# Earlier start for the score-maximum ring and the recurrence's first gates: tile-list boundary, ring shares, image-key placement and first-gate position moved

A Trainium2 kernel in raw Bass, reviewed for correctness before it was run.

## The reference

~~~python
import numpy as np
import jax
import jax.numpy as jnp
def _softmax(x, axis=-1):
    return jax.nn.softmax(x, axis=axis)
def _gelu(x):
    return jax.nn.gelu(x, approximate=True)
def _silu(x):
    return jax.nn.silu(x)
def _sigmoid(x):
    return jax.nn.sigmoid(x)
def _layernorm(x, axis=-1, eps=1e-05):
    m = jnp.mean(x, axis=axis, keepdims=True)
    v = jnp.var(x, axis=axis, keepdims=True)
    return (x - m) / jnp.sqrt(v + eps)
def _scatter_add(tgt, idx, src, axis=0):
    return tgt.at[idx].add(src)
def _segment_sum(src, seg, n):
    return jax.ops.segment_sum(src, seg, n)
kernel_name = 'mk_cond_resid_d2_seqx_r4_db304c'
def setup_inputs(seed: int=0):
    np.random.seed(seed)
    _w = jnp.asarray
    def _rec_inputs():
        import jax
        import jax.numpy as jnp
        _rk = jax.random.key(seed)
        x = -0.0002919 + 1 * jax.random.normal(jax.random.fold_in(_rk, 1), (8, 256, 256), jnp.float32)
        _lenS = 256 - jax.random.randint(jax.random.fold_in(_rk, 7), (8,), 0, max(1, 256 // 4) + 1, jnp.int32)
        _lenS2 = 256 - jax.random.randint(jax.random.fold_in(_rk, 8), (8,), 0, max(1, 256 // 4) + 1, jnp.int32)
        cond_1024 = 0.0061147 + 1.02565 * jax.random.normal(jax.random.fold_in(_rk, 11), (8, 256), jnp.float32)
        _validS = jnp.arange(256)[None, :] < _lenS[:, None]
        _validS2 = jnp.arange(256)[None, :] < _lenS2[:, None]
        _causal = jnp.tril(jnp.ones((256, 256), dtype=bool))
        mask_Bx1x1xS_ff0 = jnp.where(jnp.ones((8, 1, 1, 256), dtype=bool), 0.0, -1000000000.0).astype(jnp.float32)
        return (x, cond_1024, mask_Bx1x1xS_ff0)
    x, cond_1024, mask_Bx1x1xS_ff0 = _rec_inputs()
    def _L0_cond_setup():
        import jax, jax.numpy as jnp
        import numpy as np
        EMBED = 256
        HEADS = 16
        HDIM = EMBED // HEADS
        MASK_OUT = -10000.0
        def _split_heads(t):
            B, T, _ = t.shape
            return t.reshape(B, T, HEADS, HDIM).transpose(0, 2, 1, 3)
        key = jax.random.key(seed)
        ks = jax.random.split(key, 12)
        B, S = (4, 1023)
        scale = 0.02
        return {'word_hidden_states': jax.random.normal(ks[0], (B, S, EMBED), jnp.float32), 'image_hidden_states': jax.random.normal(ks[1], (B, EMBED), jnp.float32), 'attention_mask': jnp.zeros((B, 1, 1, S), jnp.float32), 'c_attn_w': jax.random.normal(ks[2], (EMBED, 3 * EMBED), jnp.float32) * scale, 'c_attn_b': jnp.zeros((3 * EMBED,), jnp.float32), 'c_proj_w': jax.random.normal(ks[3], (EMBED, EMBED), jnp.float32) * scale, 'c_proj_b': jnp.zeros((EMBED,), jnp.float32), 'uk_w': jax.random.normal(ks[4], (EMBED, EMBED), jnp.float32) * scale, 'uk_b': jnp.zeros((EMBED,), jnp.float32), 'uv_w': jax.random.normal(ks[5], (EMBED, EMBED), jnp.float32) * scale, 'uv_b': jnp.zeros((EMBED,), jnp.float32)}
    _L0_cond_all = _L0_cond_setup()
    _L0_cond_in = {k: v for k, v in _L0_cond_all.items() if k in ('c_attn_w', 'c_attn_b', 'c_proj_w', 'c_proj_b', 'uk_w', 'uk_b', 'uv_w', 'uv_b')}
    del _L0_cond_all
    def _L1_cond_setup():
        import jax, jax.numpy as jnp
        import numpy as np
        LATENT = 256
        key = jax.random.key(seed)
        k1, k2, k3, k4 = jax.random.split(key, 4)
        B, T, D = (64, 128, LATENT)
        h_t = jax.random.normal(k1, (B, D), dtype=jnp.float32)
        z = jax.random.normal(k2, (B, T, D), dtype=jnp.float32)
        bound = 1.0 / np.sqrt(2 * D)
        W = jax.random.uniform(k3, (D, 2 * D), minval=-bound, maxval=bound, dtype=jnp.float32)
        b = jax.random.uniform(k4, (D,), minval=-bound, maxval=bound, dtype=jnp.float32)
        alpha = jnp.full((D,), 0.1, dtype=jnp.float32)
        return {'h_t': h_t, 'z': z, 'W': W, 'b': b, 'alpha': alpha}
    _L1_cond_all = _L1_cond_setup()
    _L1_cond_in = {k: v for k, v in _L1_cond_all.items() if k in ('W', 'b', 'alpha')}
    del _L1_cond_all
    return {'x': x, 'cond_1024': cond_1024, 'mask_Bx1x1xS_ff0': mask_Bx1x1xS_ff0, 'L0_cond_c_attn_w': _L0_cond_in['c_attn_w'], 'L0_cond_c_attn_b': _L0_cond_in['c_attn_b'], 'L0_cond_c_proj_w': _L0_cond_in['c_proj_w'], 'L0_cond_c_proj_b': _L0_cond_in['c_proj_b'], 'L0_cond_uk_w': _L0_cond_in['uk_w'], 'L0_cond_uk_b': _L0_cond_in['uk_b'], 'L0_cond_uv_w': _L0_cond_in['uv_w'], 'L0_cond_uv_b': _L0_cond_in['uv_b'], 'L1_cond_W': _L1_cond_in['W'], 'L1_cond_b': _L1_cond_in['b'], 'L1_cond_alpha': _L1_cond_in['alpha']}
def reference(x, cond_1024, mask_Bx1x1xS_ff0, L0_cond_c_attn_w, L0_cond_c_attn_b, L0_cond_c_proj_w, L0_cond_c_proj_b, L0_cond_uk_w, L0_cond_uk_b, L0_cond_uv_w, L0_cond_uv_b, L1_cond_W, L1_cond_b, L1_cond_alpha):
    import jax
    import jax.numpy as jnp
    def _L0_cond_ref(word_hidden_states, image_hidden_states, attention_mask, c_attn_w, c_attn_b, c_proj_w, c_proj_b, uk_w, uk_b, uv_w, uv_b):
        import jax, jax.numpy as jnp
        import numpy as np
        EMBED = 256
        HEADS = 16
        HDIM = EMBED // HEADS
        MASK_OUT = -10000.0
        def _split_heads(t):
            B, T, _ = t.shape
            return t.reshape(B, T, HEADS, HDIM).transpose(0, 2, 1, 3)
        B, S, _ = word_hidden_states.shape
        qkv = word_hidden_states @ c_attn_w + c_attn_b
        q_word, k_word, v_word = jnp.split(qkv, 3, axis=-1)
        img = image_hidden_states[:, None, :]
        k_img = img @ uk_w.T + uk_b
        v_img = img @ uv_w.T + uv_b
        k = jnp.concatenate([k_img, k_word], axis=1)
        v = jnp.concatenate([v_img, v_word], axis=1)
        q = _split_heads(q_word)
        k = _split_heads(k)
        v = _split_heads(v)
        scores = jnp.einsum('bhqd,bhkd->bhqk', q, k) / jnp.sqrt(jnp.float32(HDIM))
        qi = jnp.arange(S)[:, None]
        kj = jnp.arange(S + 1)[None, :]
        causal = kj <= qi + 1
        scores = jnp.where(causal[None, None], scores, jnp.float32(MASK_OUT))
        zero_col = jnp.zeros(attention_mask.shape[:-1] + (1,), attention_mask.dtype)
        mask = jnp.concatenate([zero_col, attention_mask], axis=-1)
        scores = scores + mask
        attn = jax.nn.softmax(scores, axis=-1)
        out = jnp.einsum('bhqk,bhkd->bhqd', attn, v)
        out = out.transpose(0, 2, 1, 3).reshape(B, S, EMBED)
        out = out @ c_proj_w + c_proj_b
        return out
    def _L1_cond_ref(h_t, z, W, b, alpha):
        import jax, jax.numpy as jnp
        import numpy as np
        LATENT = 256
        D = h_t.shape[-1]
        Wh = W[:, :D]
        Wz = W[:, D:]
        leak = 1.0 - alpha
        def step(h, z_t):
            gate = jax.nn.sigmoid(h @ Wh.T + z_t @ Wz.T + b)
            h_new = jnp.tanh(h * leak + gate * z_t)
            return (h_new, h_new)
        _, hs = jax.lax.scan(step, h_t, jnp.swapaxes(z, 0, 1))
        return jnp.swapaxes(hs, 0, 1)
    x = x + _L0_cond_ref(x, cond_1024, mask_Bx1x1xS_ff0, L0_cond_c_attn_w, L0_cond_c_attn_b, L0_cond_c_proj_w, L0_cond_c_proj_b, L0_cond_uk_w, L0_cond_uk_b, L0_cond_uv_w, L0_cond_uv_b)
    x = x + _L1_cond_ref(cond_1024, x, L1_cond_W, L1_cond_b, L1_cond_alpha)
    return x
_drawn_inputs = setup_inputs
def setup_inputs(seed=0):
    import zlib
    import numpy as np
    out = dict(_drawn_inputs(seed))
    spreads = {'L0_cond_c_attn_b': (0.0, 0.1),
     'L0_cond_c_proj_b': (0.0, 0.1),
     'L0_cond_uk_b': (0.0, 0.8),
     'L0_cond_uv_b': (0.0, 0.8),
     'L1_cond_alpha': (0.10000000149011612, 0.6)}
    factors = {'L0_cond_c_attn_w': 2.855, 'L0_cond_uk_w': 8.0, 'L0_cond_uv_w': 8.0, 'L1_cond_b': 8.0}
    for name, (base, spread) in spreads.items():
        noise = np.random.default_rng([zlib.crc32(name.encode()), seed]).standard_normal(out[name].shape)
        drawn = base * np.exp(spread * noise) if base else spread * noise
        out[name] = jnp.asarray(drawn.astype(out[name].dtype))
    for name, factor in factors.items():
        out[name] = (out[name] * factor).astype(out[name].dtype)
    return out
~~~

## The kernel before

This version passed the check below.

Parts that the change does not touch are left out, as marked.

~~~python
import concourse.bass as bass
from concourse import mybir
from contextlib import ExitStack
F32 = mybir.dt.float32
BF16 = mybir.dt.bfloat16
F16 = mybir.dt.float16
I32 = mybir.dt.int32
ALU = mybir.AluOpType
ACT = mybir.ActivationFunctionType
AX_X = mybir.AxisListType.X
P = 128
HIDDEN_SCORE = -30000.0
PAIRS = [(0, 0), (0, 1), (1, 0), (1, 1), (0, 2), (2, 0)]
def build(nc, x, cond, mask, attn_w, attn_b, proj_w, proj_b, uk_w, uk_b, uv_w, uv_b, rec_w, rec_b, alpha, out):
    B, S, E = x.shape
    H, D = 16, 16
    EC = E // P
    TB = S // P
    G = H // 4
    HALF = B // 2
    NQ = HALF * P
    SLOTS = len(PAIRS) * D
    MASK0, SHIFT0, ROWS = SLOTS, SLOTS + 3, SLOTS + 6
    STEP = EC * B
    GS = 16
    NG = S // GS
    KP = P + 1
    QUARTERS = TB * 2
    QT = S // QUARTERS
    DUOS = QUARTERS * HALF
    UNITS = DUOS * G
    UNITS_0 = UNITS // 2
    EARLY = 3
    FIRST = (HALF + EARLY) * G
    VD = D + 1
    ctx = ExitStack()
    with ctx:
        def sb(name, shape, dt=F32):
            return ctx.enter_context(nc.sbuf_tensor(name, shape, dt))
        def sem(name):
            return ctx.enter_context(nc.semaphore(name))
        def dram(name, shape, dt):
            return nc.dram_tensor(name, shape, dt, kind="Internal").ap()
        xin = sb("xin", [P, TB, B, E])
        region = sb("region", [P, 15 * NQ])
        def view(first, count, pattern=None, **sizes):
            v = region[:, first * NQ:(first + count) * NQ]
            return v.rearrange(pattern, **sizes) if pattern else v
# ... lines 49 to 93 left out
        mask_parts = sb("mask_parts", [B, 3, TB, KP], BF16)
        Kst = sb("Kst", [P, TB, H, B * KP], BF16)
        Qst = sb("Qst", [P, 2, H, NQ], BF16)
        Qbuf = [Qst[:, 0], Qst[:, 1], xin[:].rearrange("p t b e -> p (t b e)").bitcast(BF16).rearrange(
            "p (h n) -> p h n", h=H)]
        Kimg = sb("Kimg", [P, H, B], BF16)
        Vimg = sb("Vimg", [P, G, B])
        Vflat = sb("V", [P, TB * B * H * VD + 32 - VD])
        V = Vflat[:, 0:TB * B * H * VD].rearrange("p (t b h d) -> p t b h d", t=TB, b=B, h=H)
        row_max = sb("row_max", [P, 2, H * HALF])
        shift = sb("shift", [H * HALF, P])
        shift_rest = sb("shift_rest", [H * HALF, P])
        shift_parts = sb("shift_parts", [H * HALF, 3, P], BF16)
        whT = sb("whT", [P, EC, E])
        wzT = sb("wzT", [P, EC, E])
        att_inv = sb("att_inv", [P, 512])
# ... lines 110 to 115 left out
        b_gate_rows = sb("b_gate_rows", [EC, P])
        sel_gate = sb("sel_gate", [EC, GS * STEP])
        leak = sb("leak", [P, EC])
        zq = w_rec[:].rearrange("p c e -> p (c e)").rearrange("p (a t c i) -> p a t c i", a=2, t=GS, i=2)
        Hf = sb("Hf", [P, 2 * GS, STEP])
        ones_rows = Hf[0:3, 0:GS].rearrange("p t c -> p (t c)").bitcast(BF16)
        H1 = sb("H1", [P, 2, STEP], F16)
        H2 = sb("H2", [P, 2, STEP], F16)
        gate = sb("gate", [P, 2, STEP, 2])
        def psum(name, shape):
            return ctx.enter_context(nc.psum_tensor(name, shape, F32))
        pG = psum("pG", [P, 2, 512])
        pS = psum("pS", [P, 2, 512])
        pP = psum("pP", [P, 512])
        pI = psum("pI", [P, 512])
        pV = psum("pV", [P, 512])
        pA = psum("pA", [P, 512])
        arg = pA[:, 0:4 * STEP].rearrange("p (a c i) -> p a c i", a=2, i=2)
        scr = {"k": dram("scr_k", [3, E, TB, B * KP], BF16), "q": dram("scr_q", [3, E, TB, B * P], BF16)}
        scr_img = dram("scr_img", [3, E, B], BF16)
        scr_den = dram("scr_den", [2, 4, 512], F32)
        scr_inv = dram("scr_inv", [2, 4, 512], F32)
        scr_mask = dram("scr_mask", [3, TB, B * KP], BF16)
        names = """in_x0a in_x0b in_x1 in_cond in_uk in_attn in_small in_uv in_rec in_mask in_proj consts
            tile_full act_tiles dve_tiles kq_hi kq_mid kq_rest kq_low kq_stored0 kq_stored1
            img_hi img_rest_s img_mid img_low img_stored img_stacked img_placed
            mask_p mask_stored mask_stacked ones_k ones_q ones_q2
            stack_k0 stack_k1 stack_k2 stack_k3 stack_q0 stack_q1 stack_q2 stack_q3
            ring_full ring_read shift_step shift_sent
            score_full prob_ready pv_full img_full_s img_prob raw_ready den_stored den_sent den_inverted inv_stored inv_spread att_ready proj_full z_ready
            wh_split bias_ready b_scaled h0_ready top_step w_scaled zq_ready y_ready seeded gate_sum gate_ready h_hi h_full h_low
            q_ready arg_ready yt_full yt_copied out_sent0 out_sent1""".split()
        s = {n: sem(n) for n in names}
        CONSTS = 22
        block = ctx.enter_context(nc.Block())
        def x_tiles(tb):
            return [("x", (tb, k, hf), "act") for hf in range(2) for k in range(EC)]
        def kq_tiles(kind, tb):
            return [(kind, (tb, m, hf), "act") for hf in range(2) for m in range(EC)]
        def v_tiles(tb):
            return [("v", (tb, b), "dve") for b in range(0, B, 2)]
        TILES_A = (x_tiles(0) + [("cond", (), "act")] + kq_tiles("k", 0) + kq_tiles("q", 0)
                   + [("uk", (), "act"), ("kimg", (), "act"), ("uv", (), "act"), ("vimg", (), "dve")]
                   + v_tiles(0) + x_tiles(1) + kq_tiles("k", 1) + kq_tiles("q", 1))
        TILES_B = v_tiles(1) + [("wh", (), "act"), ("wz", (), "act"), ("bg", (), "act")]
        TILES = TILES_A + TILES_B
        BANKS = 4
        def bank(n):
            return [pS[:, 0, :], pS[:, 1, :], pP[:], pI[:]][n % BANKS]
        def tiles_done(engine, n):
            return sum(t[2] == engine for t in TILES[:n + 1])
        def wait_tile_empty(eng, n):
            who = TILES[n][2]
            eng.wait_ge(s[f"{who}_tiles"], tiles_done(who, n))
        def tile_at(kind, where=None):
            return next(n for n, t in enumerate(TILES) if t[0] == kind and (where is None or t[1] == where))
        SPLITS = [t for t in TILES if t[0] in "kq"]
        SPLIT_OF = {n: i for i, n in enumerate(n for n, t in enumerate(TILES) if t[0] in "kq")}
        def wait_stored(eng, n):
            eng.wait_ge(s[f"kq_stored{n % 2}"], 16 * (n // 2 + 1))
        RING = []
        for w in range(QUARTERS):
            nh = (4, 2, 2, 1)[w]
            RING += [("max", w, duo, h, nh) for duo in range(HALF) for h in range(0, H, nh)]
            RING.append(("turn", w))
        def keys_seen(w):
            return QT * (w % 2 + 1)
        def ring_at(w):
            return RING.index(("turn", w))
        def ring_beside_tile(n):
            share = (ring_at(0) + 1) // 3 + 1
            return range(min(n * share, ring_at(0) + 1), min((n + 1) * share, ring_at(0) + 1))
        def ring_beside_unit(i):
            for w, first, units in ((1, 0, 9), (2, 9, 9), (3, 20, FIRST - 20)):
                lo, hi = ring_at(w - 1) + 1, ring_at(w) + 1
                share = -(-(hi - lo) // units)
                if first <= i < first + units:
                    return range(min(lo + (i - first) * share, hi), min(lo + (i - first + 1) * share, hi))
            return range(0)
        def probs_done(i):
            return i + 1 + max(0, i + 1 - UNITS_0)
        def starts(i):
            return 3 * (min(i, UNITS_0) - FIRST) + 4 * max(0, i - UNITS_0)
        def at_step(t):
            i = max(i for i in range(FIRST, UNITS + 4 * G) if starts(i) <= t)
            return i, t - starts(i), starts(i + 1) == t + 1, i // G, i % G
        PROJ_AT = {}
        for w in range(1, QUARTERS):
            first = starts((HALF * (w + 1) + 1) * G + 1) + 4
            PROJ_AT |= {first + (p if w == QUARTERS - 1 else 2 * p): (w, p) for p in range(EC * G)}
        Z_AT = {}
        for t_, (w_, p_) in PROJ_AT.items():
            if p_ % G == G - 1:
                Z_AT |= {t_ + 1: (w_, p_ // G, 0), t_ + 2: (w_, p_ // G, 1)}
        SEED_FROM = 8
        YT_FIRST = S // 2 + 24
        @block.sync
        def _(sp):
            def rows_of(b0, b1, tb):
                return x[b0:b1, tb * P:(tb + 1) * P, :].rearrange("b p e -> p b e")
            sp.dma_start(xin[:, 0, 0:HALF], rows_of(0, HALF, 0)).then_inc(s["in_x0a"], 16)
            sp.dma_start(xin[:, 0, HALF:B], rows_of(HALF, B, 0)).then_inc(s["in_x0b"], 16)
            sp.dma_start(w_attn, attn_w.rearrange("(c p) e -> p c e", p=P)).then_inc(s["in_attn"], 16)
            sp.dma_start(cond_in[:], cond).then_inc(s["in_cond"], 16)
            for row, vec in ((0, attn_b[0:2 * E]), (2 * EC, uk_b), (3 * EC, proj_b), (4 * EC, alpha),
                             (5 * EC, rec_b)):
                rows = vec.rearrange("(m p) -> m p", p=P)
# ... lines 223 to 232 left out
            def ones(dst, name):
                sp.dma_start(dst, ones_rows[:, None, 0:dst.shape[2]].to_broadcast(list(dst.shape))).then_inc(s[name], 16)
            ones_n = 2 * GS * STEP
            ones(Kst[SHIFT0:SHIFT0 + 3].rearrange("i t h (c n) -> i (t h c) n", n=HALF * KP // 2), "ones_k")
            ones(Qst[MASK0:MASK0 + 3].rearrange("i a h (c n) -> i (a h c) n", n=ones_n), "ones_q")
            def store_split(n):
# ... lines 239 to 241 left out
                sp.wait_ge(s["kq_low"], n + 1)
                width = NQ if kind == "q" else HALF * KP
                sp.dma_start(scr[kind][:, m * P:(m + 1) * P, tb, hf * width:(hf + 1) * width].rearrange("i p n -> p i n"),
                             parts_flat[:, n % 2, :, 0:width]).then_inc(s[f"kq_stored{n % 2}"], 16)
            def stack(kind, tb, hf):
                w = 2 * tb + hf
                last = max(n for n, t in enumerate(SPLITS) if t[0] == kind and t[1][0] == tb and t[1][2] == hf)
                wait_stored(sp, last)
                wait_stored(sp, last - 1)
                width = NQ if kind == "q" else HALF * KP
                cols = slice(hf * width, (hf + 1) * width)
                for i, (pq, pk) in enumerate(PAIRS):
# ... lines 254 to 275 left out
            for tb in range(TB):
                sp.dma_start(Kst[MASK0:MASK0 + 3, tb], scr_mask[:, tb][:, None, :].to_broadcast([3, H, B * KP])
                             ).then_inc(s["mask_stacked"], 16)
            sp.wait_ge(s["img_stored"], 16 * EC)
            for i, (pq, pk) in enumerate(PAIRS):
                sp.dma_start(Kimg[i * D:(i + 1) * D], scr_img[pk].rearrange("(h d) b -> d h b", d=D)
                             ).then_inc(s["img_stacked"], 16)
            stack("q", 0, 1)
            for j in range(4):
# ... lines 285 to 287 left out
            for n in range(8, 11):
                store_split(n)
            wait_tile_empty(sp, tile_at("x", (1, EC - 1, 1)))
            ones(Qbuf[2][MASK0:MASK0 + 3].rearrange("i h (c n) -> i (h c) n", n=ones_n), "ones_q2")
            store_split(11)
# ... lines 293 to 325 left out
        def _(pool):
# ... lines 327 to 373 left out
            def halve(g):
                tb, q0 = (g * GS) // P, (g * GS) % P
                if g >= 2:
                    pool.wait_ge(s["arg_ready"], GS * (g - 1))
                    pool.wait_ge(s["seeded"], 5 * (g - 1))
                pool.wait_ge(s["z_ready"], 2 * EC * (g * GS // QT + 1))
                for k in range(EC):
                    src = zT[:, k, tb, :, q0:q0 + GS].rearrange("p b q -> p q b")
                    pool.tensor_scalar(zq[:, g % 2, :, k * B:(k + 1) * B, 0], src, 0.5, None, ALU.mult
                                       ).then_inc(s["zq_ready"], 1)
            def add_z(g):
                tb, q0 = (g * GS) // P, (g * GS) % P
                pool.wait_ge(s["h_full"], GS * (g + 1))
                pool.wait_ge(s["zq_ready"], EC * (g + 1))
                for k in range(EC):
# ... lines 389 to 393 left out
            for g in range(NG):
                if g + 2 < NG:
                    pool.wait_ge(s["h_full"], GS * (g + 1))
                    halve(g + 2)
                add_z(g)
        @block.tensor
        def _(pe):
# ... lines 401 to 406 left out
            def first_stage(n):
# ... lines 408 to 436 left out
                elif kind in ("k", "q"):
                    tb, m, hf = where
                    wait_once("in_attn")
                    wait_tile_empty(pe, tile_at("x", (tb, EC - 1, hf if kind == "k" else 1)))
                    o = (0 if kind == "q" else E) + m * P
                    for k in range(EC):
# ... lines 443 to 449 left out
                elif kind == "kimg":
                    wait_tile_empty(pe, tile_at("uk"))
                    for m in range(EC):
                        for k in range(EC):
# ... lines 454 to 462 left out
                elif kind == "vimg":
                    wait_tile_empty(pe, tile_at("uv"))
                    for g in range(G):
                        dst = ps[:, g * B:(g + 1) * B]
                        pe.matmul(dst, b_uv[:, g * P:(g + 1) * P], ones_row[:, 0:B], start=True, stop=False,
                                  skip_group_check=True)
                        for k in range(EC):
                            last = pe.matmul(dst, uvT[:, k, g * P:(g + 1) * P], condT[:, k, :],
                                             start=False, stop=(k == EC - 1), skip_group_check=True)
                last.then_inc(s["tile_full"], 1)
            def ring(n):
                kind, w = RING[n][:2]
                qb = w // 2
                ps = pG[:, n % 2, :]
                if kind == "turn":
                    pe.wait_ge(s["ring_read"], n)
                    pe.transpose(ps[0:H * HALF, 0:P], row_max[:, w % 2, :], ident[:]).then_inc(s["ring_full"], 1)
                    return
# ... lines 481 to 484 left out
                if n >= 2:
                    pe.wait_ge(s["ring_read"], n - 1)
                cols = 1 + P * qb + keys_seen(w)
                for j in range(nh):
# ... lines 489 to 499 left out
                    last = pe.matmul(ps[:, c0 + cols - QT:c0 + cols], ident_b[:], causal_qk[:], start=False, stop=True,
                                     skip_group_check=True)
                last.then_inc(s["ring_full"], 1)
            def queries(n, h, e):
                w, b = n // HALF, 2 * (n % HALF) + e
                return Qbuf[w % 3][0:ROWS, h, b * QT:(b + 1) * QT]
            def image_scores(n):
                if n:
                    pe.wait_ge(s["img_prob"], n)
                wait_once("shift_sent", 48 * (n // HALF + 1))
                for h in range(H):
                    j, g = h % 4, h // 4
                    for e in range(2):
                        b, c = 2 * (n % HALF) + e, g * P + e * QT
                        last = pe.matmul(pI[32 * j:32 * j + 32, c:c + QT],
                                         Kimg[0:ROWS, h, b:b + 1].to_broadcast([ROWS, 32]), queries(n, h, e),
                                         start=True, stop=True, skip_group_check=True)
                last.then_inc(s["img_full_s"], 1)
            def scores(i):
                n, g = i // G, i % G
                w = n // HALF
# ... lines 521 to 526 left out
                pe.matmul(pS[:, own, :], ident_b[:], hidden.to_broadcast([P, 8, QT]),
                          start=True, stop=False, skip_group_check=True)
                for j in range(4):
                    h = 4 * g + j
                    for e in range(2):
                        b, c = 2 * (n % HALF) + e, j * P + e * QT
                        last = pe.matmul(pS[:, own, c:c + QT], Kst[0:ROWS, qb, h, b * KP + 1:(b + 1) * KP],
                                         queries(n, h, e), start=False, stop=True, skip_group_check=True)
                        if qb:
                            last = pe.matmul(pS[:, 1, c:c + QT], Kst[0:ROWS, 0, h, b * KP + 1:(b + 1) * KP],
                                             queries(n, h, e), start=True, stop=True, skip_group_check=True)
                last.then_inc(s["score_full"], 1)
            def values(i, heads=range(4)):
                n, g = i // G, i % G
                qb = n // HALF // 2
# ... lines 542 to 545 left out
                for j in heads:
                    for e in range(2):
                        b, to = 2 * (n % HALF) + e, g * P + e * QT
                        for c in range(qb + 1):
                            first = (((qb if c == 0 else 0) * B + b) * H + 4 * g + j) * VD
                            last = pe.matmul(pV[32 * j:32 * j + 32, to:to + QT], Vflat[:, first:first + 32],
                                             prob[:, i % 2, c, j * P + e * QT:j * P + (e + 1) * QT],
                                             start=(c == 0), stop=(c == qb), skip_group_check=True)
                if heads[-1] == 3:
                    last.then_inc(s["pv_full"], 1)
            def projection(w, p):
                m, g = p // G, p % G
                ps = pI if (w, m) == (QUARTERS - 1, 1) else pP
                if p == 0:
                    pe.wait_ge(s["att_ready"], G * HALF * (w + 1))
                if g == 0:
                    if (w, m) == (QUARTERS - 1, 1):
                        pe.wait_ge(s["img_prob"], DUOS)
                    elif w or m:
                        pe.wait_ge(s["z_ready"], 2 * (EC * w + m))
                ins = pe.matmul(ps[:], w_proj[:, g, m * P:(m + 1) * P],
                                att[:, w % 2, g, :, :].rearrange("p b q -> p (b q)"),
                                start=(g == 0), stop=(g == G - 1))
                if g == G - 1:
                    ins.then_inc(s["proj_full"], 1)
            for n in range(len(TILES_A)):
                first_stage(n)
            wait_once("ones_k")
            wait_once("ones_q")
            wait_once("mask_stacked", 16 * TB)
            wait_once("img_placed", 1)
            for n in range(len(TILES_B)):
                first_stage(len(TILES_A) + n)
                for r in ring_beside_tile(n):
                    ring(r)
            pe.wait_ge(s["act_tiles"], tiles_done("act", len(TILES)))
            pe.wait_ge(s["dve_tiles"], tiles_done("dve", len(TILES)))
            wait_once("in_proj", 64)
            wait_once("ones_q2")
            for i in range(FIRST):
                n, g = i // G, i % G
                scores(i)
                for r in ring_beside_unit(i):
                    ring(r)
                if i:
                    values(i - 1)
                if g == 2:
                    image_scores(n)
                for m in range(EC):
                    if i == (HALF + 1) * G + 2 + 2 * m:
                        for p in range(G):
                            projection(0, m * G + p)
            def seed(g, i):
                dst = pG[:, g % 2, 0:GS * STEP].rearrange("p (t m b) -> p m t b", t=GS, m=EC)
                if i == 0:
                    pe.wait_ge(s["zq_ready"], EC * (g + 1))
                if i == 0:
                    ins = pe.matmul(pG[:, g % 2, 0:GS * STEP], b_gate_rows[:], sel_gate[:], start=True, stop=False,
                                    skip_group_check=True)
                else:
                    k, m = (i - 1) // 2, (i - 1) % 2
                    ins = pe.matmul(dst[:, m], wzT[:, k, m * P:(m + 1) * P], zq[:, g % 2, :, k * B:(k + 1) * B, 0],
                                    start=False, stop=True, skip_group_check=True)
                ins.then_inc(s["seeded"], 1)
            pe.wait_ge(s["h0_ready"], 1)
            pe.wait_ge(s["wh_split"], 3)
            pe.wait_ge(s["ring_read"], len(RING))
            for i in range(5):
                seed(0, i)
            for m in range(EC):
                for k in range(EC):
                    last = pe.matmul(pG[:, 0, m * B:(m + 1) * B], whT[:, k, m * P:(m + 1) * P],
                                     Hf[:, 2 * GS - 1, k * B:(k + 1) * B], start=False, stop=True,
                                     skip_group_check=True)
            last.then_inc(s["gate_sum"], 1)
            def step_gates(t):
                g, st = t // GS, t % GS
                prev = (t + 1) % 2
                for part, ready, weights in ((H1, "h_hi", (0, 1)), (H2, "h_low", (0,))):
                    pe.wait_ge(s[ready], t)
                    for m in range(EC):
                        dst = pG[:, g % 2, st * STEP + m * B:st * STEP + (m + 1) * B]
                        for w in weights:
                            for k in range(EC):
                                last = pe.matmul(dst, wh_parts[:, w, k, m * P:(m + 1) * P],
                                                 part[:, prev, k * B:(k + 1) * B], start=False, stop=True,
                                                 skip_group_check=True)
                last.then_inc(s["gate_sum"], 1)
            def rows_back(n, i):
                tb, b0 = n // (B // 2), 2 * (n % (B // 2))
                if i == 0:
                    pe.wait_ge(s["y_ready"], EC * (NG // TB) * (tb + 1))
                    if n >= 2:
                        pe.wait_ge(s["yt_copied"], n - 1)
                    else:
                        pe.wait_ge(s["prob_ready"], probs_done(UNITS - 1))
                ps = pS[:, n % 2, :]
                for k in range(EC):
                    last = pe.transpose(ps[:, i * E + k * P:i * E + (k + 1) * P], zT[:, k, tb, b0 + i, :], ident[:])
                if i:
                    last.then_inc(s["yt_full"], 1)
            for t in range(S):
                g, st = t // GS, t % GS
                if t:
                    step_gates(t)
                i, phase, last_phase, n, ug = at_step(t)
                if phase == 0 and i < UNITS:
                    scores(i)
                if phase in (1, 2) and i - 1 < UNITS:
                    values(i - 1, range(2 * phase - 2, 2 * phase))
                if last_phase and ug == 1 and n < DUOS:
                    image_scores(n)
                if t in PROJ_AT:
                    projection(*PROJ_AT[t])
                if g + 1 < NG and SEED_FROM <= st < SEED_FROM + 5:
                    seed(g + 1, st - SEED_FROM)
                if 0 <= t - YT_FIRST < 4 * (B // 2) and (t - YT_FIRST) % 4 < 2:
                    rows_back((t - YT_FIRST) // 4, (t - YT_FIRST) % 4)
# ... lines 664 to 667 left out
        def _(act):
            for n, (kind, where, who) in enumerate(TILES):
# ... lines 670 to 677 left out
                elif kind == "cond":
                    act.activation(bias_cols[:], ps[:, STEP:STEP + 6 * EC], ACT.Copy).then_inc(s["bias_ready"], 1)
                    act.activation(Hf[:, 2 * GS - 1, :], ps[:, 0:STEP], ACT.Copy).then_inc(s["h0_ready"], 1)
                    act.activation(condT[:].rearrange("p k b -> p (k b)"), ps[:, 0:STEP], ACT.Copy
                                   ).then_inc(s["act_tiles"], 1)
                elif kind in ("uk", "wz"):
                    dst = {"uk": ukT, "wz": wzT[:]}[kind]
                    act.activation(dst.rearrange("p k e -> p (k e)"), ps, ACT.Copy,
                                   scale=2.0 if kind == "wz" else 1.0).then_inc(s["act_tiles"], 1)
                elif kind == "bg":
                    act.activation(b_gate_rows[:], ps[0:EC, 0:P], ACT.Copy).then_inc(s["act_tiles"], 1)
# ... lines 689 to 692 left out
                elif kind == "wh":
                    act.activation(whT[:].rearrange("p k e -> p (k e)"), ps, ACT.Copy).then_inc(s["wh_split"], 1)
                    act.activation(wh_parts[:, 0].rearrange("p k e -> p (k e)"), ps, ACT.Copy
                                   ).then_inc(s["act_tiles"], 1)
# ... lines 697 to 730 left out
            def image_weights(n):
# ... lines 732 to 734 left out
                act.activation(prob_img, pI[:], ACT.Exp).then_inc(s["img_prob"], 1)
            act.wait_ge(s["kq_mid"], len(SPLITS))
            act.wait_ge(s["kq_rest"], len(SPLITS))
            act.wait_ge(s["kq_low"], len(SPLITS))
            wait_stored(act, len(SPLITS) - 1)
            wait_stored(act, len(SPLITS) - 2)
            for i in range(FIRST):
                weights(i, range(i // UNITS_0 + 1))
# ... lines 743 to 745 left out
            for t in range(S):
                g, st = t // GS, t % GS
                act.wait_ge(s["gate_sum"], t + 1)
                if t >= 2:
                    act.wait_ge(s["arg_ready"], t - 1)
# ... lines 751 to 756 left out
                if st == 0:
                    if g >= 2:
                        act.wait_ge(s["y_ready"], EC * (g - 1))
                    else:
                        act.wait_ge(s["ones_q2"], 16)
                act.activation(Hf[:, t % (2 * GS), :], arg[:, t % 2, :, 1], ACT.Tanh).then_inc(s["h_full"], 1)
                i, phase, last_phase, n, ug = at_step(t)
                if i < UNITS and (phase == 1 or (phase == 2 and i >= UNITS_0)):
# ... lines 765 to 775 left out
        def _(dve):
# ... lines 777 to 791 left out
            def first_stage(n):
# ... lines 793 to 828 left out
                elif kind == "wh":
                    dve.wait_ge(s["act_tiles"], tiles_done("act", n))
                    dve.wait_ge(s["wh_split"], 1)
                    w = [wh_parts[:, i].rearrange("p k e -> p (k e)") for i in range(2)]
                    dve.tensor_tensor(w[1], whT[:].rearrange("p k e -> p (k e)"), w[0], ALU.subtract
                                      ).then_inc(s["wh_split"], 2)
            def scale_rows():
                dve.wait_ge(s["in_rec"], 16)
# ... lines 837 to 853 left out
                dve.tensor_scalar(b_gate, b_gate, row_scale[:, 0:1], None, ALU.mult).then_inc(s["w_scaled"], 1)
            def ring(n):
                kind, w = RING[n][:2]
                dve.wait_ge(s["ring_full"], n + 1)
                if kind == "max":
                    _, _, duo, h0, nh = RING[n]
                    cols = 1 + P * (w // 2) + keys_seen(w)
                    dve.tensor_reduce(row_max[:, w % 2].rearrange("p (h b) -> p h b", b=HALF)[:, h0:h0 + nh, duo],
                                      pG[:, n % 2, 0:nh * cols].rearrange("p (h c) -> p h c", h=nh), AX_X, ALU.max
                                      ).then_inc(s["ring_read"], 1)
                    return
                k = 5 * w
                if w:
                    dve.wait_ge(s["shift_sent"], 48 * w)
                dve.tensor_scalar(shift[:], pG[0:H * HALF, n % 2, 0:P], -1.0, None, ALU.mult
                                  ).then_inc(s["ring_read"], 1)
                dve.wait_ge(s["ring_read"], n + 1)
                dve.tensor_copy(shift_parts[:, 0], shift[:]).then_inc(s["shift_step"], 2)
                dve.wait_ge(s["shift_step"], k + 2)
# ... lines 873 to 878 left out
                                  ).then_inc(s["shift_step"], 1)
            def add_image(n, g):
                if g == 0:
                    dve.wait_ge(s["pv_full"], G * (n + 1))
                    dve.wait_ge(s["img_prob"], n + 1)
                    if n >= 2:
                        dve.wait_ge(s["att_ready"], G * (n - 1))
                for e in range(2):
                    b, c = 2 * (n % HALF) + e, slice(g * P + e * QT, g * P + (e + 1) * QT)
                    last = dve.scalar_tensor_tensor(att_raw[n % 2][:, c], prob_img[:, c], Vimg[:, g, b:b + 1],
                                                    pV[:, c], ALU.mult, ALU.add)
                last.then_inc(s["raw_ready"], 1)
            def invert(n):
                dve.wait_ge(s["den_sent"], 16 * (n + 1))
                if n:
                    dve.wait_ge(s["inv_stored"], 16 * n)
                dve.reciprocal(den_inv[:], den[:]).then_inc(s["den_inverted"], 1)
            def divide(n, g):
                w = n // HALF
                if g == 0:
                    dve.wait_ge(s["inv_spread"], 64 * (n + 1))
                    if w >= 2:
                        dve.wait_ge(s["proj_full"], EC * (w - 1))
                c = slice(g * P, (g + 1) * P)
                dve.tensor_tensor(att[:, w % 2, g, n % HALF, :], att_raw[n % 2][:, c], att_inv[:, c], ALU.mult
                                  ).then_inc(s["att_ready"], 1)
            def add_x(w, m, i):
                dve.wait_ge(s["proj_full"], EC * w + m + 1)
                ps = pI if (w, m) == (QUARTERS - 1, 1) else pP
                z = zT[:, m, w // 2, i * HALF:(i + 1) * HALF, (w % 2) * QT:(w % 2 + 1) * QT]
                p = ps[:, i * HALF * QT:(i + 1) * HALF * QT].rearrange("p (b q) -> p b q", b=HALF)
                dve.scalar_tensor_tensor(z, p, b_proj[:, m:m + 1], z, ALU.add, ALU.add).then_inc(s["z_ready"], 1)
            for n in range(len(TILES_A)):
                first_stage(n)
            dve.wait_ge(s["stack_k0"], 96)
            dve.wait_ge(s["stack_k1"], 96)
            dve.wait_ge(s["mask_stacked"], 16 * TB)
            dve.wait_ge(s["ones_k"], 16)
            dve.wait_ge(s["img_stacked"], 96)
            dve.tensor_copy(Kst[0:ROWS, 0].rearrange("p h (b n) -> p h b n", n=KP)[:, :, :, 0], Kimg[0:ROWS]
                            ).then_inc(s["img_placed"], 1)
            for n in range(len(TILES_B)):
                if n == 3:
                    scale_rows()
                first_stage(len(TILES_A) + n)
                for r in ring_beside_tile(n):
                    ring(r)
            wait_stored(dve, len(SPLITS) - 1)
            wait_stored(dve, len(SPLITS) - 2)
            for i in range(FIRST):
                n, g = i // G, i % G
                for r in ring_beside_unit(i):
                    ring(r)
                if g == 0 and n:
                    for c in range(G):
                        add_image(n - 1, c)
                if g == 2 and n:
                    invert(n - 1)
                if g == 1 and n >= 2:
                    for c in range(G):
                        divide(n - 2, c)
                for m in range(EC):
                    if i == (HALF + 1) * G + 3 + 2 * m:
                        for c in range(2):
                            add_x(0, m, c)
            def attention_piece(t, side):
                i, phase, last_phase, n, ug = at_step(t)
                if ug == 1 and phase < 2 and n - 1 < DUOS:
                    add_image(n - 1, 2 * phase + side)
                k = t - starts(G * n + 1) - 2
                if 0 <= k < 2 and n - 2 < DUOS:
                    divide(n - 2, 2 * k + side)
                if ug == 2 and phase == 2 and side == 0 and n - 1 < DUOS:
                    invert(n - 1)
                if t in Z_AT and side == 1:
                    add_x(*Z_AT[t])
            dve.wait_ge(s["h0_ready"], 1)
            for t in range(S):
                g, st = t // GS, t % GS
                prev = (t + 2 * GS - 1) % (2 * GS)
                pair = zq[:, g % 2, st]
                if t:
                    dve.wait_ge(s["h_full"], t)
                    if t >= 2:
                        dve.wait_ge(s["gate_sum"], t)
                    dve.tensor_tensor(H2[:, (t - 1) % 2], Hf[:, prev, :], H1[:, (t - 1) % 2], ALU.subtract
                                      ).then_inc(s["h_low"], 1)
                if st == 0:
                    dve.wait_ge(s["zq_ready"], EC * (g + 1))
                for k in range(EC):
                    c = slice(k * B, (k + 1) * B)
                    dve.scalar_tensor_tensor(pair[:, c, 1], Hf[:, prev, c], leak[:, k:k + 1], pair[:, c, 0],
                                             ALU.mult, ALU.add).then_inc(s["q_ready"], 1)
                attention_piece(t, 0)
# ... lines 973 to 984 left out
_INS = ["x", "cond_1024", "mask_Bx1x1xS_ff0", "L0_cond_c_attn_w", "L0_cond_c_attn_b", "L0_cond_c_proj_w",
        "L0_cond_c_proj_b", "L0_cond_uk_w", "L0_cond_uk_b", "L0_cond_uv_w", "L0_cond_uv_b", "L1_cond_W",
        "L1_cond_b", "L1_cond_alpha"]
def kernel(**inputs):
# ... lines 989 to 993 left out
    for name in _INS:
        a = np.ascontiguousarray(inputs[name])
        arrays[f"in_{name}"] = a
        args.append(nc.dram_tensor(f"in_{name}", a.shape, mybir.dt.from_np(a.dtype), kind="ExternalInput").ap())
    out = nc.dram_tensor("out_0", (8, 256, 256), F32, kind="ExternalOutput").ap()
# ... lines 999 to 1002 left out
~~~

## The change

The change tightens the schedule of a raw-semaphore attention-plus-recurrence kernel. The second half's query tiles move into the tile group that runs beside the first quarter's score-maximum ring, and the image key column is placed in `Kst` sooner so that the ring can start there. The last quarter's ring starts one unit earlier and leaves the final pre-recurrence unit free. The seed and first gate matmuls are issued before that unit's scores, so the first step's gate sum is ready when the recurrence loop begins.

~~~diff
--- before.py
+++ after.py
@@ -155,10 +155,10 @@
         def v_tiles(tb):
             return [("v", (tb, b), "dve") for b in range(0, B, 2)]
         TILES_A = (x_tiles(0) + [("cond", (), "act")] + kq_tiles("k", 0) + kq_tiles("q", 0)
                    + [("uk", (), "act"), ("kimg", (), "act"), ("uv", (), "act"), ("vimg", (), "dve")]
-                   + v_tiles(0) + x_tiles(1) + kq_tiles("k", 1) + kq_tiles("q", 1))
-        TILES_B = v_tiles(1) + [("wh", (), "act"), ("wz", (), "act"), ("bg", (), "act")]
+                   + v_tiles(0) + x_tiles(1) + kq_tiles("k", 1))
+        TILES_B = kq_tiles("q", 1) + v_tiles(1) + [("wh", (), "act"), ("wz", (), "act"), ("bg", (), "act")]
         TILES = TILES_A + TILES_B
         BANKS = 4
         def bank(n):
             return [pS[:, 0, :], pS[:, 1, :], pP[:], pI[:]][n % BANKS]
@@ -182,12 +182,12 @@
             return QT * (w % 2 + 1)
         def ring_at(w):
             return RING.index(("turn", w))
         def ring_beside_tile(n):
-            share = (ring_at(0) + 1) // 3 + 1
+            share = (ring_at(0) + 1) // 4 + 1
             return range(min(n * share, ring_at(0) + 1), min((n + 1) * share, ring_at(0) + 1))
         def ring_beside_unit(i):
-            for w, first, units in ((1, 0, 9), (2, 9, 9), (3, 20, FIRST - 20)):
+            for w, first, units in ((1, 0, 9), (2, 9, 9), (3, 19, FIRST - 20)):
                 lo, hi = ring_at(w - 1) + 1, ring_at(w) + 1
                 share = -(-(hi - lo) // units)
                 if first <= i < first + units:
                     return range(min(lo + (i - first) * share, hi), min(lo + (i - first + 1) * share, hi))
@@ -581,21 +581,8 @@
             pe.wait_ge(s["act_tiles"], tiles_done("act", len(TILES)))
             pe.wait_ge(s["dve_tiles"], tiles_done("dve", len(TILES)))
             wait_once("in_proj", 64)
             wait_once("ones_q2")
-            for i in range(FIRST):
-                n, g = i // G, i % G
-                scores(i)
-                for r in ring_beside_unit(i):
-                    ring(r)
-                if i:
-                    values(i - 1)
-                if g == 2:
-                    image_scores(n)
-                for m in range(EC):
-                    if i == (HALF + 1) * G + 2 + 2 * m:
-                        for p in range(G):
-                            projection(0, m * G + p)
             def seed(g, i):
                 dst = pG[:, g % 2, 0:GS * STEP].rearrange("p (t m b) -> p m t b", t=GS, m=EC)
                 if i == 0:
                     pe.wait_ge(s["zq_ready"], EC * (g + 1))
@@ -606,19 +593,35 @@
                     k, m = (i - 1) // 2, (i - 1) % 2
                     ins = pe.matmul(dst[:, m], wzT[:, k, m * P:(m + 1) * P], zq[:, g % 2, :, k * B:(k + 1) * B, 0],
                                     start=False, stop=True, skip_group_check=True)
                 ins.then_inc(s["seeded"], 1)
-            pe.wait_ge(s["h0_ready"], 1)
-            pe.wait_ge(s["wh_split"], 3)
-            pe.wait_ge(s["ring_read"], len(RING))
-            for i in range(5):
-                seed(0, i)
-            for m in range(EC):
-                for k in range(EC):
-                    last = pe.matmul(pG[:, 0, m * B:(m + 1) * B], whT[:, k, m * P:(m + 1) * P],
-                                     Hf[:, 2 * GS - 1, k * B:(k + 1) * B], start=False, stop=True,
-                                     skip_group_check=True)
-            last.then_inc(s["gate_sum"], 1)
+            def first_gates():
+                pe.wait_ge(s["h0_ready"], 1)
+                pe.wait_ge(s["wh_split"], 3)
+                pe.wait_ge(s["ring_read"], len(RING))
+                for i in range(5):
+                    seed(0, i)
+                for m in range(EC):
+                    for k in range(EC):
+                        last = pe.matmul(pG[:, 0, m * B:(m + 1) * B], whT[:, k, m * P:(m + 1) * P],
+                                         Hf[:, 2 * GS - 1, k * B:(k + 1) * B], start=False, stop=True,
+                                         skip_group_check=True)
+                last.then_inc(s["gate_sum"], 1)
+            for i in range(FIRST):
+                n, g = i // G, i % G
+                if i == FIRST - 1:
+                    first_gates()
+                scores(i)
+                for r in ring_beside_unit(i):
+                    ring(r)
+                if i:
+                    values(i - 1)
+                if g == 2:
+                    image_scores(n)
+                for m in range(EC):
+                    if i == (HALF + 1) * G + 2 + 2 * m:
+                        for p in range(G):
+                            projection(0, m * G + p)
             def step_gates(t):
                 g, st = t // GS, t % GS
                 prev = (t + 1) % 2
                 for part, ready, weights in ((H1, "h_hi", (0, 1)), (H2, "h_low", (0,))):
@@ -908,18 +911,19 @@
                 z = zT[:, m, w // 2, i * HALF:(i + 1) * HALF, (w % 2) * QT:(w % 2 + 1) * QT]
                 p = ps[:, i * HALF * QT:(i + 1) * HALF * QT].rearrange("p (b q) -> p b q", b=HALF)
                 dve.scalar_tensor_tensor(z, p, b_proj[:, m:m + 1], z, ALU.add, ALU.add).then_inc(s["z_ready"], 1)
             for n in range(len(TILES_A)):
+                if n == tile_at("k", (1, 0, 0)):
+                    dve.wait_ge(s["stack_k0"], 96)
+                    dve.wait_ge(s["stack_k1"], 96)
+                    dve.wait_ge(s["mask_stacked"], 16 * TB)
+                    dve.wait_ge(s["ones_k"], 16)
+                    dve.wait_ge(s["img_stacked"], 96)
+                    dve.tensor_copy(Kst[0:ROWS, 0].rearrange("p h (b n) -> p h b n", n=KP)[:, :, :, 0], Kimg[0:ROWS]
+                                    ).then_inc(s["img_placed"], 1)
                 first_stage(n)
-            dve.wait_ge(s["stack_k0"], 96)
-            dve.wait_ge(s["stack_k1"], 96)
-            dve.wait_ge(s["mask_stacked"], 16 * TB)
-            dve.wait_ge(s["ones_k"], 16)
-            dve.wait_ge(s["img_stacked"], 96)
-            dve.tensor_copy(Kst[0:ROWS, 0].rearrange("p h (b n) -> p h b n", n=KP)[:, :, :, 0], Kimg[0:ROWS]
-                            ).then_inc(s["img_placed"], 1)
             for n in range(len(TILES_B)):
-                if n == 3:
+                if n == 6:
                     scale_rows()
                 first_stage(len(TILES_A) + n)
                 for r in ring_beside_tile(n):
                     ring(r)
~~~

## The check

The check is the build for the chip, then a run in the instruction-level simulator with its race detector on. The run must end, and the outputs must be finite and agree with the reference within bounds. The ways it can end:

A. it passes
B. a data race: two accesses to the same memory (SBUF, PSUM or DRAM) that nothing orders, a PSUM bank conflict among them
C. a semaphore race: a wait that different increments can meet, or an increment or clear that is not ordered with a wait and can change what the wait sees
D. deadlock or hang: instructions wait on each other for ever, whether the build finds the cycle, the simulator stops, or the run times out
E. NaN or inf turns up in an output or on the way
F. wrong values: finite, but they differ from the reference by more than the check allows
G. a read of memory that was never written or still holds another tile's data, or an access out of bounds
H. the build refuses the kernel: no space, an operand or instruction that the hardware rules do not allow, or a check of the builder such as low-precision accumulation
I. the chip stops the program with an error

## The review, before the run

**Tile order.** `TILES = TILES_A + TILES_B` is the same list of 40 as before: k1 is 25–28, q1 29–32, v1 33–36, then wh, wz, bg. Only the boundary moves, from 33 to 29. Bank rotation `n % BANKS`, `tiles_done`, `SPLIT_OF` and the ACT loop over `TILES` therefore keep their numbers.

**Image column (`img_placed`).** The DVE copy now runs before tile 25.
- It keeps all its waits: `stack_k0`, `stack_k1`, `mask_stacked` 32, `ones_k`, `img_stacked` 96. Every earlier write to `Kst[..., 0, ...]` stays ordered before it.
- The PE still waits for `img_placed` before any ring matmul.
- k1 stacks write `tb=1`, which is disjoint.
- Cycle check: SP issues the mask and `Kimg` stacks before `for n in range(8, 11): store_split(n)`. Those need splits 0–7 and tile 14, all before DVE's tile 25.
- This is the place of least trust, because the order in which the mask and image parts are made is not shown. If they needed DVE's work at tile 25 or later, the new wait would close a cycle.

**Ring 0 beside q1.** `ring_at(0)` is 16 and the share is now 17//4+1 = 5, giving 0–5, 5–10, 10–15, 15–17 and then empty ranges.
- PE and DVE use the same function over the same 11 tiles.
- The ring uses `pG`; tiles use `pS`, `pP`, `pI`. No bank is shared.
- DVE's q1 work needs stores two splits back. In the old order those preceded the ring, so SP cannot have needed ring 0 for them.
- Quarter 0's turn has no `shift_sent` wait.

**`scale_rows`.** `n == 6` is before v1's third tile; the old position was before its fourth. Its visible wait is `in_rec`, and only one v tile trades places with it.

**Ring 3.** There are 65 entries over 8 units, share 9. Entries 83–147 run in units 19–26, with the last two in unit 26 and none in unit 27. Ring 2 ends at unit 17, so the ranges do not overlap.
- At unit 19 the PE may block for the new queries in `Qbuf[0]`. That buffer's old readers are ring 0, units 0–15 and image duos 0–3, the last at unit 14.
- DVE has no other work in unit 19, and in old unit 20 its ring preceded `add_image(4)`. DVE has therefore done the same work before the first ring-3 entry in both versions.
- The PE has issued `scores(19)` but not `values(18)`; nothing visible makes the query stack need that.
- The turn at unit 26 waits `shift_sent` 144, from the turn at unit 17.

**`first_gates` before `scores(27)`.**
- `ring_read` reaches 17+33+33+65 = 148 = `len(RING)` in DVE unit 26, so no DVE read of `pG` is in flight when the seed writes it.
- No ring follows, so the seed in `pG` bank 0 is not overwritten.
- `zq_ready` 2 comes from the Pool's `halve(0)`, which needs `z_ready` 4. `add_x(0, ...)` runs at DVE units 23 and 25, from projections at PE units 22 and 24.
- Those projections need `att_ready` 16, which `divide(3)` supplies at DVE unit 21. None of this needs `scores(27)` or `values(26)`.
- `divide(4)`, ahead of the second `add_x`, rests on `invert(4)` at unit 22 and `values(19)` at PE unit 20. There is no cycle.
- `whT`, `wzT` and `b_gate_rows` are covered by `wh_split` 3 and the full `act_tiles` wait. `Hf[:, 2*GS-1]` is covered by `h0_ready`.

**Accumulation and counts.** The seed opens the bank with `start=True`. The matmuls now between it and `step_gates(1)` write `pS`, `pV`, `pI` or `pP`, so the pending sums survive. `gate_sum` still gets one increment per step and `seeded` five per group. ACT reads `gate_sum` only after its 28 units.

**Numerics, shapes.** No operand, dtype or value changes. `seed` is defined before `first_gates`, and both before use.

**Chances.** A 86%, B 4%, C 1%, D 6%, E 0.5%, F 1%, G 1%, H 0.4%, I 0.1%.

Forecast: A.

## The result

The version passed the check.

## Which parts matter

Each of these was run through the same check:

- the change without its part at lines 159 to 160 (from `+ v_tiles(0) + x_tiles(1) + kq_tiles("k", 1) + kq_tiles("q", 1))`) of the kernel before: deadlocked ("DeadlockException: Deadlock detected! / simulate(): machine quiescent with 27 timeline(s) still parked — deadlock: /   core 0 I-10645: parked on SemWait { wait: SyncWait { sync_type: semaphore, id: 113, ant_name: Some("act_tiles"), wait_mode: sem_ge_imm, wait_value: Some(29), wait_reg: None }, receive_overhead_ns: 11 }")
- the change without its part at lines 610 to 620 (from `pe.wait_ge(s["h0_ready"], 1)`) of the kernel before: deadlocked ("DeadlockException: Deadlock detected! / simulate(): machine quiescent with 19 timeline(s) still parked — deadlock: /   core 0 I-1126: parked on SemWait { wait: SyncWait { sync_type: semaphore, id: 143, ant_name: Some("ring_read"), wait_mode: sem_ge_imm, wait_value: Some(148), wait_reg: None }, receive_overhead_ns: 12 }")
- the change without its part at lines 912 to 921 (from `first_stage(n)`) of the kernel before: passed the check

## Why

The version passed. The runs with a part left out show which positions are tied together.

**Tile list and `scale_rows`.** The 40 tiles keep their order, so `bank(n)`, `tiles_done` and ACT's loop over `TILES` see the same numbers. Only the boundary moves, and `if n == 6:` counts from that boundary.
- After the change `TILES_B` holds q1 at 0–3, v1 at 4–7 and wh at 8. `scale_rows()` at 6 comes before wh.
- With the old boundary kept, v1 is 0–3, wh is 4, wz is 5 and bg is 6. That run deadlocked with a wait for `act_tiles` at 29.
- The act tiles number 28 through q1, so wh is the 29th. The printed DVE line in its wh branch, `dve.wait_ge(s["act_tiles"], tiles_done("act", n))`, has exactly that value.
- In DVE's order the waiter, wh at index 4, stands before the holder, `scale_rows()` at index 6. DVE waits for ACT's wh tile. That tile presumably needs the scaled weights, which DVE would produce only later. The wait for `w_scaled` is on a left-out line, so this link is inferred.

**Image column.** The run without the part at lines 912 to 921 passed. That part holds both the earlier copy and `if n == 6:`, so that run copied after `TILES_A` and called `scale_rows()` at index 3. Neither new position is needed to pass the check under the new boundary. The early copy is safe too: it keeps all five waits, the PE still waits for `img_placed` before its first ring entry, and k1 stacks into another `tb` slice. The full run found no cycle there.

**Ring shares.** Ring 0 is 17 entries at share 5. PE and DVE use the same `ring_beside_tile`. Ring 3 is entries 83–147 at share 9 over units 19–26, so unit 26 holds 146 and 147 and unit 27 holds none.

**First gates.** `first_gates()` stands before `scores(27)` and before unit 27's ring call in the PE's order. It waits for `pe.wait_ge(s["ring_read"], len(RING))`, which is 17+33+33+65 = 148.
- DVE can reach 148 because every ring entry has been issued by PE unit 26. The same wait keeps the seed off `pG` until DVE has finished reading it.
- The seed also needs `zq_ready` 2, hence `z_ready` 4. Those come from `add_x(0, ...)` at DVE units 23 and 25, after projections at PE units 22 and 24.
- A small slip would break this. With `(3, 20, FIRST - 20)` kept, entries 146 and 147 would fall in unit 27. The PE would then wait for 148 ahead of its own last two ring calls. Not run.

**The moved loop.** The run without the part at lines 610 to 620 deadlocked on `ring_read` 148. That part also carries the re-inserted `for i in range(FIRST)` loop, while its old copy stays deleted. The PE waits directly after the tile stage, with only ring entries 0–16 issued. DVE's unit loop comes after its tile stage and needs `ring_full` 18 for entry 17, which nothing now supplies. This run shows that the loop must exist. It does not test the place of `first_gates`.

**Not settled.** The share divisor and the 20-to-19 change were not run alone. Whether the change saves time is not shown. The Pool's early work and the PE's stack waits are on left-out lines.

## On a chip

The pass covers ordering and values in the simulator, and no chip run is shown. The PSUM page of the Trainium skill says that a `first_mm` matmul clears written-bits over its whole bank in the quadrants it writes and that overlapping use of one bank and quadrant by two engines raises an error, so a chip run would still have to confirm that the earlier seed in `pG` bank 0 stays clear of DVE's reads; in the code this rests on the wait for `ring_read` 148. Nothing shown measures the time gained.

## The review in hindsight

The forecast was right. The steps that decided it were the ring count, "Entries 83–147 run in units 19–26, with the last two in unit 26 and none in unit 27", and the chain from `zq_ready` back to PE units 22 and 24. Together they show that the `ring_read` and `zq_ready` waits in `first_gates()` need no PE work placed after it.

There is one gap. On `scale_rows` the review said "only one v tile trades places with it". That count is right, but the review compared the call with v1 and never with wh. The order that matters, by the inference above, is that the call comes before wh's DVE stage, which is index 8 in the new list and 4 in the old. The run with the old list deadlocked at wh's `act_tiles` value of 29, so this literal index has to be checked against the boundary.

The place it trusted least, the early image copy, passed as changed. It also passed when put back after `TILES_A`, so it was a scheduling choice. The cycle the review feared there did not exist in the run.

## What to carry to other kernels

When the boundary between two tile lists moves, recount every literal index that is relative to a list, and check that the producer still stands before the first wait in its own engine that needs it. Here the index 6 was safe in the new list and deadlocked in the old one. When a wait for a full count moves earlier in an engine's stream, check that everything that engine itself issues towards the count, directly or through another engine, stands before the new place. When a run leaves out one part of a moved block, check whether the block still exists at all before reading its deadlock as evidence about the position.
